# Rework of the aggregation-bank tables and of the scalar engine's evacuate-and-clear path, with address loads moved ahead of use

A Trainium2 kernel in raw Bass, reviewed for correctness before it was run.

## The reference

~~~python
import numpy as np
import jax
import jax.numpy as jnp
def _softmax(x, axis=-1):
    return jax.nn.softmax(x, axis=axis)
def _gelu(x):
    return jax.nn.gelu(x, approximate=True)
def _silu(x):
    return jax.nn.silu(x)
def _sigmoid(x):
    return jax.nn.sigmoid(x)
def _layernorm(x, axis=-1, eps=1e-05):
    m = jnp.mean(x, axis=axis, keepdims=True)
    v = jnp.var(x, axis=axis, keepdims=True)
    return (x - m) / jnp.sqrt(v + eps)
def _scatter_add(tgt, idx, src, axis=0):
    return tgt.at[idx].add(src)
def _segment_sum(src, seg, n):
    return jax.ops.segment_sum(src, seg, n)
kernel_name = 'mk_gnn_ffn_d1_gnn_r8_3f4dca'
def setup_inputs(seed: int=0):
    np.random.seed(seed)
    _w = jnp.asarray
    def _rec_inputs():
        import jax
        import jax.numpy as jnp
        _gk = jax.random.key(seed)
        x = -0.0003713 + 1 * jax.random.normal(jax.random.fold_in(_gk, 1), (6250, 256), jnp.float32)
        src = jax.random.randint(jax.random.fold_in(_gk, 2), (100000,), 0, 6250, jnp.int32)
        dst = jnp.minimum((6250 * jax.random.uniform(jax.random.fold_in(_gk, 3), (100000,)) ** 2.0).astype(jnp.int32), 49999)
        _o = jnp.argsort(dst, stable=True)
        src = src[_o]
        dst = dst[_o]
        return (x, src, dst)
    x, src, dst = _rec_inputs()
    def _L0_gnn_setup():
        import jax, jax.numpy as jnp
        import numpy as np
        N = 6250
        E = 125000
        IN = 256
        H = 4
        D = 64
        OUT = 256
        key = jax.random.key(seed)
        k0, k1, k2, k3, k4 = jax.random.split(key, 5)
        x = jax.random.normal(k0, (N, IN), dtype=jnp.float32)
        edge_index = jax.random.randint(k1, (2, E), 0, N, dtype=jnp.int32)
        W = jax.random.normal(k2, (H, IN, D), dtype=jnp.float32) * 0.05
        attn = jax.random.normal(k3, (H, 2 * D), dtype=jnp.float32) * 0.05
        W_out = jax.random.normal(k4, (H * D, OUT), dtype=jnp.float32) * 0.05
        return {'x': x, 'edge_index': edge_index, 'W': W, 'attn': attn, 'W_out': W_out}
    _L0_gnn_all = _L0_gnn_setup()
    _L0_gnn_in = {k: v for k, v in _L0_gnn_all.items() if k in ('W', 'attn', 'W_out')}
    del _L0_gnn_all
    def _L0_ffn_setup():
        import jax, jax.numpy as jnp
        import numpy as np
        NUM_EXPERTS = 8
        TOP_K = 2
        B, S, D = (8, 1024, 256)
        def _moe(tokens, router_w, w1, b1, w2, b2):
            N = tokens.shape[0]
            E = router_w.shape[0]
            logits = tokens.astype(jnp.float32) @ router_w.astype(jnp.float32).T
            probs = jax.nn.softmax(logits, axis=-1)
            rw, re = jax.lax.top_k(probs, TOP_K)
            if TOP_K > 1:
                rw = rw / jnp.maximum(rw.sum(-1, keepdims=True), 1e-12)
            rw = rw.astype(tokens.dtype)
            combine = jnp.zeros((N, E), tokens.dtype).at[jnp.arange(N)[:, None], re].set(rw)
            out = tokens
            for e in range(E):
                h = jax.nn.gelu(tokens @ w1[e] + b1[e], approximate=False)
                y = h @ w2[e] + b2[e]
                out = out + combine[:, e:e + 1] * y
            return out
        key = jax.random.key(seed)
        ks = jax.random.split(key, 4)
        scale = 1.0 / np.sqrt(D).astype(np.float32)
        return {'input_embeddings': jax.random.normal(ks[0], (B, S, D), jnp.float32), 'router_w': jax.random.normal(ks[1], (NUM_EXPERTS, D), jnp.float32) * scale, 'w1': jax.random.normal(ks[2], (NUM_EXPERTS, D, D), jnp.float32) * scale, 'b1': jnp.zeros((NUM_EXPERTS, D), jnp.float32), 'w2': jax.random.normal(ks[3], (NUM_EXPERTS, D, D), jnp.float32) * scale, 'b2': jnp.zeros((NUM_EXPERTS, D), jnp.float32)}
    _L0_ffn_all = _L0_ffn_setup()
    _L0_ffn_in = {k: v for k, v in _L0_ffn_all.items() if k in ('router_w', 'w1', 'b1', 'w2', 'b2')}
    del _L0_ffn_all
    return {'x': x, 'src': src, 'dst': dst, 'L0_gnn_W': _L0_gnn_in['W'], 'L0_gnn_attn': _L0_gnn_in['attn'], 'L0_gnn_W_out': _L0_gnn_in['W_out'], 'L0_ffn_router_w': _L0_ffn_in['router_w'], 'L0_ffn_w1': _L0_ffn_in['w1'], 'L0_ffn_b1': _L0_ffn_in['b1'], 'L0_ffn_w2': _L0_ffn_in['w2'], 'L0_ffn_b2': _L0_ffn_in['b2']}
def reference(x, src, dst, L0_gnn_W, L0_gnn_attn, L0_gnn_W_out, L0_ffn_router_w, L0_ffn_w1, L0_ffn_b1, L0_ffn_w2, L0_ffn_b2):
    import jax
    import jax.numpy as jnp
    def _L0_gnn_ref(x, edge_index, W, attn, W_out):
        import jax, jax.numpy as jnp
        import numpy as np
        N = 6250
        E = 125000
        IN = 256
        H = 4
        D = 64
        OUT = 256
        src, dst = (edge_index[0], edge_index[1])
        h = jnp.einsum('ni,hid->nhd', x, W)
        h_src = h[src]
        h_dst = h[dst]
        a_src, a_dst = (attn[:, :D], attn[:, D:])
        e = jnp.einsum('ehd,hd->eh', h_src, a_src) + jnp.einsum('ehd,hd->eh', h_dst, a_dst)
        e = jnp.where(e > 0, e, 0.2 * e)
        e_max = jax.ops.segment_max(e, dst, num_segments=N)
        e_stable = jnp.minimum(e - e_max[dst], 20.0)
        alpha = jnp.exp(e_stable)
        alpha_sum = jax.ops.segment_sum(alpha, dst, num_segments=N)
        alpha_norm = alpha / (alpha_sum[dst] + 1e-08)
        msg = alpha_norm[:, :, None] * h_src
        out_h = jax.ops.segment_sum(msg, dst, num_segments=N)
        return out_h.reshape(N, H * D) @ W_out
    def _L0_ffn_ref(input_embeddings, router_w, w1, b1, w2, b2):
        import jax, jax.numpy as jnp
        import numpy as np
        NUM_EXPERTS = 8
        TOP_K = 2
        B, S, D = (8, 1024, 256)
        def _moe(tokens, router_w, w1, b1, w2, b2):
            N = tokens.shape[0]
            E = router_w.shape[0]
            logits = tokens.astype(jnp.float32) @ router_w.astype(jnp.float32).T
            probs = jax.nn.softmax(logits, axis=-1)
            rw, re = jax.lax.top_k(probs, TOP_K)
            if TOP_K > 1:
                rw = rw / jnp.maximum(rw.sum(-1, keepdims=True), 1e-12)
            rw = rw.astype(tokens.dtype)
            combine = jnp.zeros((N, E), tokens.dtype).at[jnp.arange(N)[:, None], re].set(rw)
            out = tokens
            for e in range(E):
                h = jax.nn.gelu(tokens @ w1[e] + b1[e], approximate=False)
                y = h @ w2[e] + b2[e]
                out = out + combine[:, e:e + 1] * y
            return out
        b, s, d = input_embeddings.shape
        tokens = input_embeddings.reshape(b * s, d)
        return _moe(tokens, router_w, w1, b1, w2, b2).reshape(b, s, d)
    edge_index = jnp.stack([src, dst])
    x = x + _L0_gnn_ref(_layernorm(x, axis=-1), edge_index, L0_gnn_W, L0_gnn_attn, L0_gnn_W_out)
    x = x + _L0_ffn_ref(_layernorm(x, axis=-1)[None], L0_ffn_router_w, L0_ffn_w1, L0_ffn_b1, L0_ffn_w2, L0_ffn_b2)[0]
    return x
_drawn_inputs = setup_inputs
def setup_inputs(seed=0):
    import zlib
    import numpy as np
    out = dict(_drawn_inputs(seed))
    spreads = {'L0_ffn_b1': (0.0, 0.328), 'L0_ffn_b2': (0.0, 0.1)}
    factors = {}
    for name, (base, spread) in spreads.items():
        noise = np.random.default_rng([zlib.crc32(name.encode()), seed]).standard_normal(out[name].shape)
        drawn = base * np.exp(spread * noise) if base else spread * noise
        out[name] = jnp.asarray(drawn.astype(out[name].dtype))
    for name, factor in factors.items():
        out[name] = (out[name] * factor).astype(out[name].dtype)
    return out
~~~

## The kernel before

This version passed the check below.

Parts that the change does not touch are left out, as marked.

~~~python
from contextlib import ExitStack
import concourse.bass as bass
from concourse import mybir
F32 = mybir.dt.float32
F32R = mybir.dt.float32r
BF16 = mybir.dt.bfloat16
I32 = mybir.dt.int32
U32 = mybir.dt.uint32
ALU = mybir.AluOpType
ACT = mybir.ActivationFunctionType
AX = mybir.AxisListType.X
ENG = mybir.EngineType
P = 128
BIG = 1.0e30
EPS = 1e-5
Q = 125
BT = 16
def gnn_ffn_kernel(nc, x, src, dst, W, attn, W_out, rw, w1, b1, w2, b2, out):
    N, D = x.shape
    E = src.shape[0]
    H, _, DH = W.shape
    NE = rw.shape[0]
    KC = D // P
    HW = DH + 1
    ROW = H * HW
    WIDE = ROW + H
    NB = N // Q
    CH = 800
    NCH = E // CH
    assert NB * Q == N and NCH * CH == E and NCH <= P and NB <= P
    TILES = (E + (P - 1) * NB) // P
    NBAT = -(-max(TILES, (E + P * NB) // P) // BT)
    NTS = NBAT * BT
    G = -(-(NTS + 1) // P)
    GT = G * P
    QUADS = BT // 4
    RING = 3
    AB = 3
    ZW = BT * H
    OHQ = 4
    GB = 3
    GROUPS = -(-NB // GB)
    size = lambda g: min(GB, NB - g * GB)
    parts = lambda g: [range(0, 2)] + ([range(2, 3)] if size(g) == 3 else [])
    START = 8
    PER = 3 * BT
    most = (E + P * NB) // P
    def tiles_of(g):
        nb = min(NB, (g + 1) * GB)
        return NTS if nb == NB else most * nb // NB
    def internal(name, shape, dt=F32):
        return nc.dram_tensor(name, shape, dt, kind="Internal").ap()
    table = internal("table", (N, ROW))
    dstP = internal("dstP", (E + 131, 1), I32)
    srcP = internal("srcP", (E + P, 1), I32)
    flag_d = internal("flag_d", (GT, P + 1))
    relb_d = internal("relb_d", (GT, P), BF16)
    mask_d = internal("mask_d", (4, GT))
    tab_d = internal("tab_d", (5, GT), I32)
    with ExitStack() as ctx:
        def sb(name, shape, dt=F32):
            return ctx.enter_context(nc.sbuf_tensor(name, shape, dt))
        ident = sb("ident", [P, P])
        wout_sb = sb("wout_sb", [P, KC, D])
        w1h, w1l = (sb(n, [P, NE, KC, D], F32R) for n in ("w1h", "w1l"))
        w2_sb = sb("w2_sb", [P, NE, KC, D])
        b1_sb = sb("b1_sb", [P, NE, KC])
        b2_sb = sb("b2_sb", [NE, D])
# ... lines 69 to 82 left out
        with ExitStack() as st:
            def s1(name, shape, dt=F32):
                return st.enter_context(nc.sbuf_tensor(name, shape, dt))
            def sem(name):
                return st.enter_context(nc.semaphore("p_" + name))
            bank = [st.enter_context(nc.psum_tensor(f"bank{i}", [P, 512], F32)) for i in range(8)]
# ... lines 89 to 95 left out
            CUT = [0, 10, 22, 36, NB]
            NCK = len(CUT) - 1
            HB = 20
            RS = HB // 2
# ... lines 100 to 120 left out
            iota0, iota1, nR, cR, scP, pex, dev, eqR, tR, tN, wR, onesR = (
                s1(n, [P, NB]) for n in ("iota0", "iota1", "nR", "cR", "scP", "pex", "dev", "eqR", "tR", "tN", "wR", "onesR"))
            nI = s1("nI", [P, NB], I32)
            mx, r0, r0b, pr0 = (s1(n, [P, 1]) for n in ("mx", "r0", "r0b", "pr0"))
            rotF = s1("rotF", [P, GROUPS * 4])
            iotaG = s1("iotaG", [P, GROUPS * 4])
            rotB = s1("rotB", [P, GROUPS * 4])
            tauC = s1("tauC", [P, G])
            tauE = s1("tauE", [P, G])
            tau1 = s1("tau1", [P, G])
            le1, le2 = (s1(n, [P, G, NB]) for n in ("le1", "le2"))
            nle, inn, ew, lastT, firstT, e0, jj, jnext, bmod, blk, blkb = (s1(n, [P, G]) for n in ("nle", "inn", "ew", "lastT", "firstT", "e0", "jj", "jnext", "bmod", "blk", "blkb"))
            e0I = s1("e0I", [P, G], I32)
            jI = s1("jI", [P, G], I32)
            win = s1("win", [P, G, P + 2], I32)
            winF = s1("winF", [P, G, P + 2])
            srcW = s1("srcW", [P, G, P], I32)
            srcF = s1("srcF", [P, G, P])
            rel = s1("rel", [P, G, P])
            relb = s1("relb", [P, G, P], BF16)
            flg = s1("flg", [P, G, P + 1])
            drowI = srcW[0:NB].rearrange("p g e -> p (g e)")[:, 0:CH]
            drowF = rel[0:NB].rearrange("p g e -> p (g e)")[:, 0:CH]
            cont, single, contn = (s1(n, [P, G]) for n in ("cont", "single", "contn"))
            vals = s1("vals", [P, G, 9])
            rows = s1("rows", [9, GT])
            rowsI = s1("rowsI", [9, GT], I32)
            padI = s1("padI", [1, 3, P + 2], I32)
            (pads, setup, ident_ok, first_ld, pad_cp, ld_w, ld_a, ld_r, dv, d1, m1, ch_ok, drow_ld, d2, m2, e0_ok, dwin_ld,
             swin_ld, st_ok, sd_in, sd_out, rs_ok, w_ok, ws_ok, at_ok, wc_ok, warm_ok, bn_ok, tr, trc, pr, prc, dN_ok, relT, relTc, srcT, srcTc, valT, valTc, rwT,
             idx_st, sel_ok) = (sem(n) for n in (
                "pads setup ident_ok first_ld pad_cp ld_w ld_a ld_r dv d1 m1 ch_ok drow_ld d2 m2 e0_ok dwin_ld "
                "swin_ld st_ok sd_in sd_out rs_ok w_ok ws_ok at_ok wc_ok warm_ok bn_ok tr trc pr prc dN_ok relT relTc srcT srcTc valT valTc rwT "
                "idx_st sel_ok").split())
            ld_x = [sem(f"ld_x{c}") for c in range(NCK)]
            row_st = [sem(f"row_st{u}") for u in range(RS)]
# ... lines 157 to 159 left out
            SPLIT = 112
# ... lines 161 to 164 left out
            SRCAT, RELAT, ROOT = 40, 46, [7, 19, 27]
            with nc.Block() as block:
                @block.sync
                def _(sp):
# ... lines 169 to 178 left out
                    for m in range(NB // 2):
                        if m == NB // 2 - 1:
                            sp.wait_ge(st_ok, 2)
                            sp.dma_start(relb_d.rearrange("(g q) e -> q g e", q=P), relb[:, :, :]).then_inc(idx_st, 16)
                            sp.wait_ge(st_ok, 3)
                            sp.dma_start(flag_d.rearrange("(g q) e -> q g e", q=P), flg[:, :, :]).then_inc(idx_st, 16)
                        sp.wait_ge(prc, 2 * m + 2)
                        v = 2 * m % HB
                        for lo, hi in ((0, SPLIT), (SPLIT, Q)):
                            sp.dma_start(tv[lo:hi, 2 * m:2 * m + 2, :], hrow[lo:hi, v:v + 2, :]).then_inc(row_st[m % RS], 16)
                    sp.wait_ge(valTc, 2)
                    sp.dma_start(mask_d, rows[0:4, :]).then_inc(idx_st, 16)
                    sp.dma_start(tab_d, rowsI[4:9, :]).then_inc(idx_st, 16)
                    sp.wait_ge(idx_st, 64)
                    for u in range(RS):
                        sp.wait_ge(row_st[u], stores[u])
                @block.gpsimd
                def _(pool):
                    gp = nc.gpsimd
                    imp = dict(allow_small_or_imprecise_dtypes=True)
                    gp.memset(ident[:], 0.0).then_inc(ident_ok, 1)
                    pool.wait_ge(ident_ok, 1)
# ... lines 201 to 212 left out
                    gp.memset(onesR[:], 1.0).then_inc(setup, 1)
                    gp.memset(offR[:, NB:NB + 1], float(E)).then_inc(setup, 1)
                    gp.memset(zc[:], 0.0).then_inc(setup, 1)
                    gp.memset(eps_sb[:], EPS).then_inc(setup, 1)
                    gp.memset(root_[:], -0.5).then_inc(setup, 1)
# ... lines 218 to 220 left out
                    pool.indirect_dma_start(out=drowI[:, :], out_offset=None, in_=dst.rearrange("(c e) -> c e", e=CH),
                                            in_offset=bass.IndirectOffsetOnAxis(ap=chI[:, 0:1], axis=0)).then_inc(drow_ld, 16)
                    pool.wait_ge(e0_ok, 1)
                    pool.wait_ge(pad_cp, 16 * 5)
                    for g in range(G):
                        pool.indirect_dma_start(out=win[:, g, :], out_offset=None, in_=dstP[:, :],
                                                in_offset=bass.IndirectOffsetOnAxis(ap=e0I[:, g:g + 1], axis=0)).then_inc(dwin_ld, 16)
                    for g in range(G):
                        pool.indirect_dma_start(out=srcW[:, g, :], out_offset=None, in_=srcP[:, :],
                                                in_offset=bass.IndirectOffsetOnAxis(ap=e0I[:, g:g + 1], axis=0)).then_inc(swin_ld, 16)
                @block.vector
                def _(dve):
# ... lines 233 to 249 left out
                    v.tensor_copy(selT[:, :].rearrange("p (k h) -> p k h", h=H),
                                  ident[0:H, 0:H].unsqueeze(1).to_broadcast([H, BT, H])).then_inc(sel_ok, 1)
                    dve.wait_ge(setup, 16)
                    dve.wait_ge(m1, 1)
# ... lines 254 to 337 left out
                    variance(3)
                    link(v.tensor_tensor(le2[:, :, :], tB(tN), cB(tau1), ALU.is_equal))
                    link(v.tensor_reduce(lastT[:, :], le2[:, :, :], AX, ALU.add))
                    link(v.tensor_tensor(le2[:, :, :], tB(tR), cB(tauC), ALU.is_equal))
                    link(v.tensor_reduce(firstT[:, :], le2[:, :, :], AX, ALU.add))
                    link(v.tensor_scalar(jj[:, :], nle[:, :], -1.0, None, ALU.add))
                    link(v.tensor_scalar(blk[:, :], jj[:, :], r0[:, 0:1], None, ALU.add))
                    link(v.tensor_scalar(blkb[:, :], blk[:, :], float(NB), -float(NB), ALU.is_ge, ALU.mult))
                    link(v.tensor_tensor(blk[:, :], blk[:, :], blkb[:, :], ALU.add))
                    link(v.tensor_tensor(jnext[:, :], jj[:, :], lastT[:, :], ALU.add))
                    link(v.tensor_scalar(jnext[:, :], jnext[:, :], float(NB - 1), None, ALU.min))
                    for col, a, more in ((4, jj, 0.0), (5, jnext, 1.0), (8, jj, 2.0)):
                        link(v.tensor_scalar(bmod[:, :], a[:, :], more, None, ALU.add))
                        link(v.tensor_scalar(blkb[:, :], bmod[:, :], 171.0, None, ALU.mult))
                        link(v.tensor_copy(jI[:, :], blkb[:, :]))
                        link(v.tensor_scalar(jI[:, :], jI[:, :], 9, None, ALU.arith_shift_right))
                        link(v.tensor_copy(blkb[:, :], jI[:, :]))
                        link(v.scalar_tensor_tensor(blkb[:, :], blkb[:, :], -3.0, bmod[:, :], ALU.mult, ALU.add))
                        link(v.tensor_scalar(vals[:, :, col], blkb[:, :], 512.0, None, ALU.mult))
                    link(v.tensor_scalar(vals[:, :, 6], blk[:, :], float(3 * H), None, ALU.mult))
                    link(v.scalar_tensor_tensor(blkb[:, :], jj[:, :], -float(NB), firstT[:, :], ALU.add, ALU.mult))
                    link(v.tensor_scalar(blkb[:, :], blkb[:, :], float(NB - 1), float(ROW), ALU.add, ALU.mult))
                    link(v.tensor_scalar(vals[:, :, 7], blkb[:, :], 0.0, None, ALU.max))
# ... lines 361 to 388 left out
                    link(v.tensor_tensor(contn[:, :], winF[:, :, P], winF[:, :, P + 1], ALU.is_equal))
                    link(v.tensor_tensor(contn[:, :], contn[:, :], lastT[:, :], ALU.is_gt))
                    link(v.tensor_tensor(contn[:, :], contn[:, :], single[:, :], ALU.mult))
                    link(v.tensor_tensor(single[:, :], single[:, :], cont[:, :], ALU.mult))
                    for k, a in enumerate((cont, single, contn)):
                        link(v.tensor_scalar(vals[:, :, k], a[:, :], BIG, -BIG, ALU.mult, ALU.add))
                    link(v.tensor_copy(vals[:, :, 3], rel[:, :, 0]))
                    dve.sem_inc(st_ok, 1)
                    two_banks((bank[6][:, 0:512], bank[7][:, 0:hi]), relE[:, 0:512], relE[:, 512:GT], relT, 1, relTc)
                    dve.wait_ge(valT, 1)
                    link(v.tensor_copy(rows[:, 0:512], bank[6][0:9, 0:512]))
                    link(v.tensor_copy(rows[:, 512:GT], bank[7][0:9, 0:hi]))
                    dve.sem_inc(valTc, 1)
                    link(v.tensor_copy(rowsI[:, :], rows[:, :]))
                    dve.sem_inc(valTc, 1)
                    dve.wait_ge(rwT, 1)
                    rT = bank[5][:, 256:256 + KC * NE].rearrange("p (k e) -> p k e", k=KC)
                    link(v.tensor_copy(rwh[:, :, :], rT))
                    link(v.tensor_tensor(rwl[:, :, :], rT, rwh[:, :, :], ALU.subtract))
                    dve.wait_ge(dN_ok, NB)
                    d3v = d3[0:Q, :].rearrange("p (b h s) -> p b h s", b=NB, s=3)
# ... lines 410 to 416 left out
                def _(pe):
                    T = nc.tensor
                    pe.wait_ge(ident_ok, 2)
                    pe.wait_ge(setup, 16)
                    pe.wait_ge(d1, 1)
                    T.matmul(bank[5][0:NB, 0:NCH], onesP[0:NCH, 0:NB], diag1[:, :], start=True, stop=True).then_inc(m1, 1)
                    def turn(b):
                        if b in CUT:
# ... lines 425 to 430 left out
                    def product(b):
# ... lines 432 to 437 left out
                        m.then_inc(pr, 1)
                    def turns(a, n, done):
                        for g in range(G):
                            t = T.transpose(bank[6 + g // 4][0:n, g % 4 * P:(g % 4 + 1) * P], a[:, g, :], ident[:])
                        t.then_inc(done, 1)
                    pe.wait_ge(ld_a, 16)
                    T.matmul(bank[7][:, 0:H * 2 * DH], onesP[0:1, :], att1[:, :], start=True, stop=True).then_inc(at_ok, 1)
                    turn(0)
                    turn(1)
# ... lines 447 to 452 left out
                    for b in range(NB):
# ... lines 454 to 456 left out
                        if b == 3:
                            pe.wait_ge(d2, 1)
                            T.matmul(bank[5][:, 128:128 + NB], onesP[0:NB, :], diag2[:, :], start=True, stop=True).then_inc(m2, 1)
                        if b == SRCAT:
                            pe.wait_ge(st_ok, 1)
                            turns(srcF, P, srcT)
                        if b == RELAT:
                            pe.wait_ge(st_ok, 2)
                            pe.wait_ge(srcTc, 2)
                            turns(rel, P, relT)
                        if b == NB - 1:
                            pe.wait_ge(st_ok, 4)
                            pe.wait_ge(relTc, 2)
                            turns(vals, 9, valT)
                            pe.wait_ge(ld_r, 16)
                            for k in range(KC):
                                t = T.transpose(bank[5][:, 256 + k * NE:256 + (k + 1) * NE], rwr[:, k * P:(k + 1) * P], ident[0:NE, 0:NE])
                            t.then_inc(rwT, 1)
                @block.scalar
                def _(act):
                    A = nc.scalar
                    act.dma_start(att1[:, :], attn.rearrange("(o h) d -> o (h d)", o=1)).then_inc(ld_a, 16)
                    for h in range(H):
                        act.dma_start(wraw[:, :, h, :], W[h].rearrange("(k p) d -> p k d", p=P)).then_inc(ld_w, 16)
                    act.dma_start(rwr[:, :], rw).then_inc(ld_r, 16)
                    act.wait_ge(setup, 16)
                    A.activation(warm[:, :], eps_sb[:, :], ACT.Sqrt, bias=zc[:, 0:1]).then_inc(warm_ok, 1)
                    act.wait_ge(ld_w, 16 * H)
                    for k in range(KC):
                        A.copy(wcat[:, k, 0:ROW].rearrange("p (h w) -> p h w", h=H)[:, :, 0:DH], wraw[:, k]).then_inc(wc_ok, 1)
                    def root(c):
                        b0, b1_ = CUT[c], CUT[c + 1]
                        act.wait_ge(sd_in, c + 1)
                        A.activation(sd[0:Q, b0:b1_], var[0:Q, b0:b1_], ACT.Sqrt, bias=eps_sb[0:Q, 0:1]).then_inc(sd_out, 1)
                    def copy_t(b):
                        act.wait_ge(tr, b + 1)
                        if b >= 2:
                            act.wait_ge(pr, b - 1)
                        A.copy(xnT[:, b % 2].rearrange("p k n -> p (k n)"), bank[b % 2][:, 0:KC * Q]).then_inc(trc, 1)
                    def copy_h(b):
                        act.wait_ge(pr, b + 1)
# ... lines 498 to 500 left out
                        if b in CUT:
                            act.wait_ge(rs_ok, CUT.index(b) + 1)
                        A.mul(hrow[0:Q, b % HB, :], bank[2 + b % 3][0:Q, 0:ROW], rstd[0:Q, b:b + 1]).then_inc(prc, 1)
                        A.mul(dN[0:Q, b, :], bank[2 + b % 3][0:Q, ROW:WIDE], rstd[0:Q, b:b + 1]).then_inc(dN_ok, 1)
                    copy_t(0)
                    for b in range(NB):
# ... lines 507 to 513 left out
        with ExitStack() as st:
            def s2(name, shape, dt=F32):
                return st.enter_context(nc.sbuf_tensor(name, shape, dt))
            def sem(name):
                return st.enter_context(nc.semaphore("e_" + name))
            agg_ps = st.enter_context(nc.psum_tensor("agg_ps", [P, AB, 512], F32))
            aggf = agg_ps[:, :, :].rearrange("p b c -> p (b c)")
            kbank, hb0, hb1, ob0, ob1 = (st.enter_context(nc.psum_tensor(n, [P, 512], F32))
# ... lines 522 to 529 left out
            iota_ps = kbank[:, 320:320 + P]
            sc_ps = kbank[:, 480:480 + H]
            rings = [s2(f"ring{r}", [P, BT, ROW]) for r in range(RING)]
            gathered = [sem(f"gathered{r}") for r in range(RING)]
            ring4 = [a[:, :, :].rearrange("p k (h w) -> p k h w", h=H) for a in rings]
            oh = s2("oh", [P, OHQ, 4, P])
            OT = s2("OT", [P, BT * P], BF16)
            flags = s2("flags", [ZW, 2, P + 1])
            masks = s2("masks", [H, 2, 4, BT + 1])
            tabs = s2("tabs", [1, 3, 5, BT], I32)
            dsum, eC, arg = (s2(n, [P, ZW]) for n in ("dsum", "eC", "arg"))
            FR = s2("FR", [ZW, 2 * P])
            Xm = s2("Xm", [ZW, 2, BT])
            EX = s2("EX", [H, 2, 2, BT + 1])
            CC = s2("CC", [H, 2, BT])
            tt_ = s2("tt_", [H, 1])
            DG = s2("DG", [H, H])
            ohF = s2("ohF", [H, P])
            CB = s2("CB", [ZW, 2])
# ... lines 549 to 556 left out
            EVEN = GB * Q + GB * Q % 2
# ... lines 558 to 577 left out
            S = {n: sem(n) for n in (
# ... lines 579 to 587 left out
            WHY = "worked out on the chip from a block number that is at most NB - 1"
            def loads(eng, ap, top_):
                return nc.values_load_multi_w_load_instructions(ap, engines=[eng], min_val=0, max_val=top_,
                                                                skip_runtime_bounds_check_because=WHY)[1]
            FETCHED = 16 * 4
            fetched = lambda b: FETCHED * (b // RING + 1)
            HC = lambda g, e, f: 2 * NE * g + 2 * e + f + 1
            YC = lambda g, e, i: NE * GB * g + size(g) * e + i + 1
            TC = lambda g, part: 2 * g + part + 1
            NC_ = lambda g: GB * g + size(g)
            bytes_of = lambda g: 16 * (GB * (g // 2) + size(g))
            LAST = START + 3 * GROUPS
            def place(it):
                return ((it - START) // 3, (it - START) % 3 * BT) if it >= START - 3 else (None, 0)
            with nc.Block() as block:
                @block.sync
                def _(sp):
                    def fetch(b):
# ... lines 606 to 611 left out
                        if b >= 3:
                            sp.wait_ge(S["agg"], BT * (b - 2))
                            sp.wait_ge(S["ev"], BT * (b - 2) - 1)
                            if b > 3:
                                sp.wait_ge(S["rs"], b - 3)
                        sp.dma_start(OT[:, :], relb_d[t0:t0 + BT, :].rearrange("t e -> (t e)").partition_broadcast(P)).then_inc(fld[r], 16)
                        sp.dma_start(flags[:, b % 2, :], flag_d[t0:t0 + BT, :].unsqueeze(1).to_broadcast([BT, H, P + 1])).then_inc(fld[r], 16)
                        sp.dma_start(masks[:, b % 2], mask_d[:, t0:t0 + BT + 1].partition_broadcast(H)).then_inc(fld[r], 16)
                        sp.dma_start(tabs[0:1, b % 3], tab_d[:, t0:t0 + BT].unsqueeze(0)).then_inc(fld[r], 16)
                    def load_x(g):
                        u = g % 2
# ... lines 623 to 625 left out
                        for i in range(size(g)):
                            sp.dma_start(y[0:Q, u, i, :], x[bass.ds(rows_[i], Q), :]).then_inc(x_ld[u], 16)
                    def store_y(g):
                        u = g % 2
                        sp.wait_ge(S["ya"], YC(g, NE - 1, size(g) - 1))
                        rows_ = loads(ENG.SP, rotI[0:1, g, :], (NB - 1) * Q)
                        for i in range(size(g)):
                            sp.dma_start(out[bass.ds(rows_[i], Q), :], y[0:Q, u, i, :]).then_inc(y_st[u], 16)
                    fetch(0)
                    for it in range(-1, LAST):
# ... lines 636 to 653 left out
                    for u in range(2):
                        sp.wait_ge(y_st[u], bytes_of(GROUPS - 1 if (GROUPS - 1) % 2 == u else GROUPS - 2))
                @block.gpsimd
                def _(pool):
                    gp = nc.gpsimd
                    def gathers(b, q):
                        if b >= RING:
                            pool.wait_ge(S["agg"], BT * (b - RING) + 4 * q + 4)
                        for k in range(4 * q, 4 * q + 4):
                            t = b * BT + k
                            pool.indirect_dma_start(out=rings[b % RING][:, k, :], out_offset=None, in_=table[:, :],
                                                    in_offset=bass.IndirectOffsetOnAxis(ap=srcE[:, t:t + 1], axis=0)).then_inc(gathered[b % RING], 16)
                    def deviations(g):
                        n = size(g)
                        pool.wait_ge(S["va"], g + 1)
                        if g > 0:
                            pool.wait_ge(S["xk"], NC_(g - 1))
                        gp.tensor_tensor(rstd[0:Q, 0:n], mv[0:Q, 0:n, 1], root_[0:Q, 0:1].to_broadcast([Q, n]), ALU.pow).then_inc(S["sq"], 1)
                    for it in range(-RING, LAST):
                        for q in range(QUADS):
# ... lines 674 to 680 left out
                def _(dve):
# ... lines 682 to 692 left out
                    def transposed_onehot(b):
                        dve.wait_ge(fld[b % RING], fetched(b))
                        v.tensor_scalar(OT[:, :], OT[:, :], pid[:, 0:1], None, ALU.is_equal).then_inc(S["otc"], 1)
                    def onehot(b, q):
# ... lines 697 to 700 left out
                        v.tensor_tensor(oh[:, (4 * b + q) % OHQ], iota_ps.unsqueeze(1).to_broadcast([P, 4, P]),
                                        relE[:, t0:t0 + 4].unsqueeze(2).to_broadcast([P, 4, P]), ALU.is_equal).then_inc(S["oh"], 1)
                    def front(b):
                        dve.wait_ge(S["D"], b + 1)
                        link(v.tensor_reduce(dsum[:, :], D_ps.rearrange("p (c s) -> p c s", s=3), AX, ALU.add))
                        dve.wait_ge(gathered[b % RING], 16 * BT * (b // RING + 1))
                        zv = dsum[:, :].rearrange("p (k h) -> p k h", h=H)
                        link(v.tensor_tensor(zv, ring4[b % RING][:, :, :, DH], zv, ALU.add))
# ... lines 709 to 743 left out
                    def rescale(b):
                        dve.wait_ge(S["sc"], b + 1)
                        dve.wait_ge(S["agg"], BT * b)
                        dve.wait_ge(S["zr"], BT * b - 1)
                        a = aggf[:, bass.ds(first["at"], ROW)].rearrange("p (h w) -> p h w", h=H)
                        v.tensor_tensor(a, a, sc[:, :].unsqueeze(2).to_broadcast([P, H, HW]), ALU.mult).then_inc(S["rs"], 1)
                    def message(b, q):
                        if q == 0:
                            dve.wait_ge(S["al"], 2 * (b + 1))
                        m = ring4[b % RING][:, 4 * q:4 * q + 4, :, 0:DH]
                        al = alpha_ps[:, 4 * H * q:4 * H * (q + 1)].rearrange("p (k h) -> p k h", h=H).unsqueeze(3)
                        v.tensor_tensor(m, m, al.to_broadcast([P, 4, H, DH]), ALU.mult).then_inc(S["msg"], 1)
                    def edges(it, k):
                        b = it + 1
# ... lines 758 to 786 left out
                    def divide(g):
                        n, j0 = size(g), g * GB
                        dve.wait_ge(S["ev"], tiles_of(g))
                        link(v.tensor_scalar(den[0:Q, 0:n, :], acc4[0:Q, j0:j0 + n, :, DH], 1e-8, None, ALU.add))
                        link(v.reciprocal(rden[0:Q, 0:n, :], den[0:Q, 0:n, :]))
                        if g > 0:
                            dve.wait_ge(S["tu"], TC(g - 1, 1))
                        v.tensor_tensor(xn[0:Q, 0:n, :].rearrange("p b (h w) -> p b h w", h=H), acc4[0:Q, j0:j0 + n, :, 0:DH],
                                        rden[0:Q, 0:n, :].unsqueeze(3).to_broadcast([Q, n, H, DH]), ALU.mult).then_inc(S["on"], 1)
                    def residual(g, part):
                        u, blocks = g % 2, parts(g)[part]
# ... lines 798 to 838 left out
                    def differences(g):
# ... lines 840 to 842 left out
                        link(v.tensor_tensor(dif[0:Q, 0:n, 0:NE], lg[0:Q, 0:n, :], first.to_broadcast([Q, n, NE]), ALU.subtract))
                        v.tensor_tensor(dif[0:Q, 0:n, NE:NE + 2], top[0:Q, 0:n, 0:2], first.to_broadcast([Q, n, 2]), ALU.subtract).then_inc(S["dif"], 1)
                    def combine(g):
                        u, n = g % 2, size(g)
# ... lines 847 to 945 left out
                def _(pe):
                    T = nc.tensor
                    def d_of_edges(b, half):
                        if half == 0:
                            pe.wait_ge(fld[b % RING], fetched(b))
                            pe.wait_ge(S["otc"], b + 1)
                            if b > 0:
# ... lines 953 to 979 left out
                    def bank_of_tiles(b, h):
                        if h == 0:
                            pe.wait_ge(fld[b % RING], fetched(b))
                        half["at"] = loads(ENG.PE, tabs[0:1, b % 3, 0, 8 * h:8 * h + 8], (AB - 1) * 512)
                    def aggregate(b, k):
# ... lines 985 to 992 left out
                        elif t > 1:
                            pe.wait_ge(S["zr"], t - 1)
                        T.matmul(aggf[:, bass.ds(half["at"][k % 8], ROW)], oh[:, (4 * b + q) % OHQ, k % 4, :], rings[b % RING][:, k, :],
                                 start=False, stop=True, skip_group_check=True).then_inc(S["agg"], 1)
# ... lines 997 to 1026 left out
                    def output(g, e, i):
                        last = size(g) - 1
                        if i == 0:
                            pe.wait_ge(S["gl"], HC(g, e, 1))
                            if e > 0:
                                pe.wait_ge(S["ya"], YC(g, e - 1, 2 if last == 2 else 0))
                            elif g > 0:
                                pe.wait_ge(S["ya"], YC(g - 1, NE - 1, 2))
# ... lines 1035 to 1135 left out
                    for it in range(-1, LAST):
                        p, s0 = place(it)
                        for k in range(BT):
                            edges(it, k)
                            s = s0 + k
                            if p is not None and 0 <= p < GROUPS:
                                experts(p, s)
                            if p is not None and p + 1 < GROUPS:
                                if s // 6 == NE - 1 and s % 6 in (0, 2):
                                    hidden(p + 1, 0, s % 6 // 2)
                                prepare(p + 1, s)
                            ahead(it, k)
                @block.scalar
                def _(act):
                    A = nc.scalar
                    accf = acc[:, :, :].rearrange("p b c -> p (b c)")
                    half = {}
                    def evacuate(b, k):
                        t, h = b * BT + k, k // 8
                        if k == 0:
                            act.wait_ge(fld[b % RING], fetched(b))
                        if k % 8 == 0:
                            part = slice(8 * h, 8 * h + 8)
                            half["zero"] = loads(ENG.Activation, tabs[0:1, b % 3, 1, part], (AB - 1) * 512)
                            half["from"] = loads(ENG.Activation, tabs[0:1, b % 3, 4, part], (AB - 1) * 512)
                            half["to"] = loads(ENG.Activation, tabs[0:1, b % 3, 3, part], (NB - 1) * ROW)
                        if t == 0:
                            act.wait_ge(S["am"], 1)
                        else:
                            act.wait_ge(S["agg"], t)
                            if t > 1:
                                act.wait_ge(S["ev"], t - 1)
                            A.copy(accf[:, bass.ds(half["to"][k % 8], ROW)], aggf[:, bass.ds(half["from"][k % 8], ROW)]).then_inc(S["ev"], 1)
                            act.wait_ge(S["ev"], t)
                            act.wait_ge(S["zr"], t)
                        A.copy(aggf[:, bass.ds(half["zero"][k % 8], ROW)], zc[:, 0:1].to_broadcast([P, ROW])).then_inc(S["zr"], 1)
                    def evacuate_last():
                        act.wait_ge(S["agg"], NTS)
                        act.wait_ge(S["ev"], NTS - 1)
                        A.copy(acc[:, NB - 1, :], agg_ps[:, (NB - 1) % AB, 0:ROW]).then_inc(S["ev"], 1)
                    GELUS = [s for s in range(3 * BT) if s % 6 in (0, 2)]
                    LATE = {26: 2, 42: 2, 44: 1}
                    def table_of_exp():
                        A.activation(warm2[:, :], zc[0:1, 0:1], ACT.Exp).then_inc(S["wm"], 1)
                    def weigh(b):
                        act.wait_ge(S["arg"], b + 1)
# ... lines 1182 to 1184 left out
                        A.activation(alpha_ps, arg[:, :], ACT.Exp).then_inc(S["al"], 1)
                        A.activation(ring4[b % RING][:, :, :, DH], arg[:, :].rearrange("p (k h) -> p k h", h=H), ACT.Exp).then_inc(S["al"], 1)
                        A.activation(sc[:, :], scA[:, :], ACT.Exp).then_inc(S["sc"], 1)
                    def gelu(g, e, f):
# ... lines 1189 to 1195 left out
                    def prepare(g, s):
                        u, n = g % 2, size(g)
                        if s == 11 or (s == 17 and n == 3):
# ... lines 1199 to 1203 left out
                            elif g > 0:
                                act.wait_ge(S["yb"], TC(g - 1, len(parts(g - 1)) - 1))
                            A.copy(oT[:, 0:len(blocks)].rearrange("p b k c -> p (b k c)"), ob1[:, 0:len(blocks) * KC * Q]).then_inc(S["oc"], 1)
                        elif s == 29 or (s == 31 and n == 3):
                            part = 0 if s == 29 else 1
# ... lines 1209 to 1219 left out
                    def high_w1(e):
                        act.wait_ge(ld_w1, 16)
                        A.copy(w1h[:, e, :, :], w1raw[:, e, :, :]).then_inc(S["w1c"], 1)
                    def weights(g):
                        act.wait_ge(S["ct"], g + 1)
                        act.wait_ge(S["pj"], TC(g, len(parts(g)) - 1))
                        A.copy(cT[:, 0:size(g) * Q], ob1[0:NE, 0:size(g) * Q]).then_inc(S["cc"], 1)
                    for it in range(-1, LAST):
                        p, s0 = place(it)
                        for k in range(BT):
# ... lines 1230 to 1233 left out
                            if it == 0 and k >= BT - NE:
                                high_w1(k - BT + NE)
                            elif it == NBAT and k == 0:
                                evacuate_last()
                            if k == 9 and it + 1 < NBAT and p is not None:
                                table_of_exp()
                            if k == 10 and it + 1 < NBAT:
                                weigh(it + 1)
                            if p is None:
                                continue
                            s = s0 + k
                            if p + 1 < GROUPS:
                                prepare(p + 1, s)
                            if s == 1 and 0 <= p < GROUPS:
                                weights(p)
                            for at in GELUS:
                                if at + LATE.get(at, 0) == s:
                                    e, f = at // 6 + 1, at % 6 // 2
                                    if e < NE and 0 <= p < GROUPS:
                                        gelu(p, e, f)
                                    elif e == NE and p + 1 < GROUPS:
                                        gelu(p + 1, 0, f)
_INS = ['x', 'src', 'dst', 'L0_gnn_W', 'L0_gnn_attn', 'L0_gnn_W_out', 'L0_ffn_router_w', 'L0_ffn_w1', 'L0_ffn_b1', 'L0_ffn_w2', 'L0_ffn_b2']
_OUTS = [((6250, 256), 'float32')]
def kernel(**inputs):
    import numpy as _np
    import concourse.bacc as _bacc
    from concourse import mybir as _mybir
    from concourse.bass_utils import run_bass_kernel_spmd as _run
    nc = _bacc.Bacc("TRN2", target_bir_lowering=False, num_devices=1)
    arrays, args = {}, []
    for name in _INS:
        a = _np.ascontiguousarray(inputs[name])
        arrays[f"in_{name}_dram"] = a
        args.append(nc.dram_tensor(f"in_{name}_dram", a.shape, _mybir.dt.from_np(a.dtype), kind="ExternalInput").ap())
    for i, (shape, dtype) in enumerate(_OUTS):
        dt = _mybir.dt.from_np(_np.dtype(dtype))
        args.append(nc.dram_tensor(f"out_{i}_dram", shape, dt, kind="ExternalOutput").ap())
# ... lines 1272 to 1276 left out
~~~

## The change

The per-tile table of bank addresses drops from five columns to four. A tile now evacuates the bank of the block before its own and clears that same bank, so one address serves both the copy and the zeroing. The scalar engine also reads its addresses a few steps before the half batch that needs them, so the register loads no longer stand at the head of each group of eight tiles. The three-bank rotation, the semaphores and the row table keep their meaning.

~~~diff
--- before.py
+++ after.py
@@ -55,9 +55,9 @@
     srcP = internal("srcP", (E + P, 1), I32)
     flag_d = internal("flag_d", (GT, P + 1))
     relb_d = internal("relb_d", (GT, P), BF16)
     mask_d = internal("mask_d", (4, GT))
-    tab_d = internal("tab_d", (5, GT), I32)
+    tab_d = internal("tab_d", (4, GT), I32)
     with ExitStack() as ctx:
         def sb(name, shape, dt=F32):
             return ctx.enter_context(nc.sbuf_tensor(name, shape, dt))
         ident = sb("ident", [P, P])
@@ -128,9 +128,9 @@
             tauC = s1("tauC", [P, G])
             tauE = s1("tauE", [P, G])
             tau1 = s1("tau1", [P, G])
             le1, le2 = (s1(n, [P, G, NB]) for n in ("le1", "le2"))
-            nle, inn, ew, lastT, firstT, e0, jj, jnext, bmod, blk, blkb = (s1(n, [P, G]) for n in ("nle", "inn", "ew", "lastT", "firstT", "e0", "jj", "jnext", "bmod", "blk", "blkb"))
+            nle, inn, ew, lastT, firstT, e0, jj, bmod, blk, blkb = (s1(n, [P, G]) for n in ("nle", "inn", "ew", "lastT", "firstT", "e0", "jj", "bmod", "blk", "blkb"))
             e0I = s1("e0I", [P, G], I32)
             jI = s1("jI", [P, G], I32)
             win = s1("win", [P, G, P + 2], I32)
             winF = s1("winF", [P, G, P + 2])
@@ -141,11 +141,11 @@
             flg = s1("flg", [P, G, P + 1])
             drowI = srcW[0:NB].rearrange("p g e -> p (g e)")[:, 0:CH]
             drowF = rel[0:NB].rearrange("p g e -> p (g e)")[:, 0:CH]
             cont, single, contn = (s1(n, [P, G]) for n in ("cont", "single", "contn"))
-            vals = s1("vals", [P, G, 9])
-            rows = s1("rows", [9, GT])
-            rowsI = s1("rowsI", [9, GT], I32)
+            vals = s1("vals", [P, G, 8])
+            rows = s1("rows", [8, GT])
+            rowsI = s1("rowsI", [8, GT], I32)
             padI = s1("padI", [1, 3, P + 2], I32)
             (pads, setup, ident_ok, first_ld, pad_cp, ld_w, ld_a, ld_r, dv, d1, m1, ch_ok, drow_ld, d2, m2, e0_ok, dwin_ld,
              swin_ld, st_ok, sd_in, sd_out, rs_ok, w_ok, ws_ok, at_ok, wc_ok, warm_ok, bn_ok, tr, trc, pr, prc, dN_ok, relT, relTc, srcT, srcTc, valT, valTc, rwT,
              idx_st, sel_ok) = (sem(n) for n in (
@@ -187,9 +187,9 @@
                         for lo, hi in ((0, SPLIT), (SPLIT, Q)):
                             sp.dma_start(tv[lo:hi, 2 * m:2 * m + 2, :], hrow[lo:hi, v:v + 2, :]).then_inc(row_st[m % RS], 16)
                     sp.wait_ge(valTc, 2)
                     sp.dma_start(mask_d, rows[0:4, :]).then_inc(idx_st, 16)
-                    sp.dma_start(tab_d, rowsI[4:9, :]).then_inc(idx_st, 16)
+                    sp.dma_start(tab_d, rowsI[4:8, :]).then_inc(idx_st, 16)
                     sp.wait_ge(idx_st, 64)
                     for u in range(RS):
                         sp.wait_ge(row_st[u], stores[u])
                 @block.gpsimd
@@ -343,11 +343,9 @@
                     link(v.tensor_scalar(jj[:, :], nle[:, :], -1.0, None, ALU.add))
                     link(v.tensor_scalar(blk[:, :], jj[:, :], r0[:, 0:1], None, ALU.add))
                     link(v.tensor_scalar(blkb[:, :], blk[:, :], float(NB), -float(NB), ALU.is_ge, ALU.mult))
                     link(v.tensor_tensor(blk[:, :], blk[:, :], blkb[:, :], ALU.add))
-                    link(v.tensor_tensor(jnext[:, :], jj[:, :], lastT[:, :], ALU.add))
-                    link(v.tensor_scalar(jnext[:, :], jnext[:, :], float(NB - 1), None, ALU.min))
-                    for col, a, more in ((4, jj, 0.0), (5, jnext, 1.0), (8, jj, 2.0)):
+                    for col, a, more in ((4, jj, 0.0), (5, jj, 2.0)):
                         link(v.tensor_scalar(bmod[:, :], a[:, :], more, None, ALU.add))
                         link(v.tensor_scalar(blkb[:, :], bmod[:, :], 171.0, None, ALU.mult))
                         link(v.tensor_copy(jI[:, :], blkb[:, :]))
                         link(v.tensor_scalar(jI[:, :], jI[:, :], 9, None, ALU.arith_shift_right))
@@ -395,10 +393,10 @@
                     link(v.tensor_copy(vals[:, :, 3], rel[:, :, 0]))
                     dve.sem_inc(st_ok, 1)
                     two_banks((bank[6][:, 0:512], bank[7][:, 0:hi]), relE[:, 0:512], relE[:, 512:GT], relT, 1, relTc)
                     dve.wait_ge(valT, 1)
-                    link(v.tensor_copy(rows[:, 0:512], bank[6][0:9, 0:512]))
-                    link(v.tensor_copy(rows[:, 512:GT], bank[7][0:9, 0:hi]))
+                    link(v.tensor_copy(rows[:, 0:512], bank[6][0:8, 0:512]))
+                    link(v.tensor_copy(rows[:, 512:GT], bank[7][0:8, 0:hi]))
                     dve.sem_inc(valTc, 1)
                     link(v.tensor_copy(rowsI[:, :], rows[:, :]))
                     dve.sem_inc(valTc, 1)
                     dve.wait_ge(rwT, 1)
@@ -466,9 +464,9 @@
                             turns(rel, P, relT)
                         if b == NB - 1:
                             pe.wait_ge(st_ok, 4)
                             pe.wait_ge(relTc, 2)
-                            turns(vals, 9, valT)
+                            turns(vals, 8, valT)
                             pe.wait_ge(ld_r, 16)
                             for k in range(KC):
                                 t = T.transpose(bank[5][:, 256 + k * NE:256 + (k + 1) * NE], rwr[:, k * P:(k + 1) * P], ident[0:NE, 0:NE])
                             t.then_inc(rwT, 1)
@@ -535,9 +533,9 @@
             oh = s2("oh", [P, OHQ, 4, P])
             OT = s2("OT", [P, BT * P], BF16)
             flags = s2("flags", [ZW, 2, P + 1])
             masks = s2("masks", [H, 2, 4, BT + 1])
-            tabs = s2("tabs", [1, 3, 5, BT], I32)
+            tabs = s2("tabs", [1, 3, 4, BT], I32)
             dsum, eC, arg = (s2(n, [P, ZW]) for n in ("dsum", "eC", "arg"))
             FR = s2("FR", [ZW, 2 * P])
             Xm = s2("Xm", [ZW, 2, BT])
             EX = s2("EX", [H, 2, 2, BT + 1])
@@ -1148,28 +1146,33 @@
                 @block.scalar
                 def _(act):
                     A = nc.scalar
                     accf = acc[:, :, :].rearrange("p b c -> p (b c)")
-                    half = {}
+                    closed, row_of = {}, {}
+                    def addresses(it, k):
+                        b, h = (it, 1) if k < 8 else (it + 1, 0)
+                        if not 0 <= b < NBAT:
+                            return
+                        if k == 11:
+                            act.wait_ge(fld[b % RING], fetched(b))
+                        part = slice(8 * h, 8 * h + 8)
+                        if k in (5, 11):
+                            row_of[h] = loads(ENG.Activation, tabs[0:1, b % 3, 3, part], (NB - 1) * ROW)
+                        elif k in (7, 15):
+                            closed[h] = loads(ENG.Activation, tabs[0:1, b % 3, 1, part], (AB - 1) * 512)
                     def evacuate(b, k):
                         t, h = b * BT + k, k // 8
-                        if k == 0:
-                            act.wait_ge(fld[b % RING], fetched(b))
-                        if k % 8 == 0:
-                            part = slice(8 * h, 8 * h + 8)
-                            half["zero"] = loads(ENG.Activation, tabs[0:1, b % 3, 1, part], (AB - 1) * 512)
-                            half["from"] = loads(ENG.Activation, tabs[0:1, b % 3, 4, part], (AB - 1) * 512)
-                            half["to"] = loads(ENG.Activation, tabs[0:1, b % 3, 3, part], (NB - 1) * ROW)
+                        bank_ = aggf[:, bass.ds(closed[h][k % 8], ROW)]
                         if t == 0:
                             act.wait_ge(S["am"], 1)
                         else:
                             act.wait_ge(S["agg"], t)
                             if t > 1:
                                 act.wait_ge(S["ev"], t - 1)
-                            A.copy(accf[:, bass.ds(half["to"][k % 8], ROW)], aggf[:, bass.ds(half["from"][k % 8], ROW)]).then_inc(S["ev"], 1)
+                            A.copy(accf[:, bass.ds(row_of[h][k % 8], ROW)], bank_).then_inc(S["ev"], 1)
                             act.wait_ge(S["ev"], t)
                             act.wait_ge(S["zr"], t)
-                        A.copy(aggf[:, bass.ds(half["zero"][k % 8], ROW)], zc[:, 0:1].to_broadcast([P, ROW])).then_inc(S["zr"], 1)
+                        A.copy(bank_, zc[:, 0:1].to_broadcast([P, ROW])).then_inc(S["zr"], 1)
                     def evacuate_last():
                         act.wait_ge(S["agg"], NTS)
                         act.wait_ge(S["ev"], NTS - 1)
                         A.copy(acc[:, NB - 1, :], agg_ps[:, (NB - 1) % AB, 0:ROW]).then_inc(S["ev"], 1)
@@ -1239,8 +1242,9 @@
                                 table_of_exp()
                             if k == 10 and it + 1 < NBAT:
                                 weigh(it + 1)
                             if p is None:
+                                addresses(it, k)
                                 continue
                             s = s0 + k
                             if p + 1 < GROUPS:
                                 prepare(p + 1, s)
@@ -1252,8 +1256,9 @@
                                     if e < NE and 0 <= p < GROUPS:
                                         gelu(p, e, f)
                                     elif e == NE and p + 1 < GROUPS:
                                         gelu(p + 1, 0, f)
+                            addresses(it, k)
 _INS = ['x', 'src', 'dst', 'L0_gnn_W', 'L0_gnn_attn', 'L0_gnn_W_out', 'L0_ffn_router_w', 'L0_ffn_w1', 'L0_ffn_b1', 'L0_ffn_w2', 'L0_ffn_b2']
 _OUTS = [((6250, 256), 'float32')]
 def kernel(**inputs):
     import numpy as _np
~~~

## The check

The check is the build for the chip, then a run in the instruction-level simulator with its race detector on. The run must end, and the outputs must be finite and agree with the reference within bounds. The ways it can end:

A. it passes
B. a data race: two accesses to the same memory (SBUF, PSUM or DRAM) that nothing orders, a PSUM bank conflict among them
C. a semaphore race: a wait that different increments can meet, or an increment or clear that is not ordered with a wait and can change what the wait sees
D. deadlock or hang: instructions wait on each other for ever, whether the build finds the cycle, the simulator stops, or the run times out
E. NaN or inf turns up in an output or on the way
F. wrong values: finite, but they differ from the reference by more than the check allows
G. a read of memory that was never written or still holds another tile's data, or an access out of bounds
H. the build refuses the kernel: no space, an operand or instruction that the hardware rules do not allow, or a check of the builder such as low-precision accumulation
I. the chip stops the program with an error

## The review, before the run

**Table layout.** `vals` has 8 columns: 0–3 masks and rel, 4 = `jj % 3`, 5 = `(jj + 2) % 3`, 6 = block, 7 = row. `rowsI[4:8]` maps to `tabs` indices 0..3. The scalar engine reads index 1 (closed bank) and 3 (row), and PE still reads 0. The shapes `[4, GT]` and `[1, 3, 4, BT]` agree. Every visible `jnext` use is gone. `171*x >> 9` is exact for x up to 51. Safe.

**Prefetch coverage.** At `it = -1`, k = 11 waits `fld[0]` and loads `row_of[0]`; k = 15 loads `closed[0]`. At `it = 0`, k = 5 and 7 load half 1, after which k = 8 uses it. `closed[h]` is reloaded only after `evacuate(it, 7)` or `(it, 15)`. `row_of[1]` and `row_of[0]` are separate entries, so early loads overwrite nothing in use. Both the `p is None` path and the normal path call `addresses`. At most 24 values are live, as before.

**Reuse of `tabs`.** Loads now happen earlier, so `fetch(b)` behind `S["ev"] >= BT*(b-2)-1` still follows them. The wait at k = 11 comes after `weigh(it + 1)` at k = 10. That already needs batch `it + 1` through `arg`, so no new cycle appears. Safe.

**PE against the clear.** Bank `jj % 3` is last cleared by the last tile of block `jj-2`, at most tile t0-2 when block `jj` begins at t0. PE waits `S["zr"] >= t - 1`, which covers tiles 0..t0-2. While the scalar engine works on tile t, PE can reach only t+1, in bank `jj` or `jj+1`; the closed bank is `jj-1`. No PE collision.

**Rescale.** It touches bank `jj` of tile BT·b and waits `zr >= BT*b - 1`. Tile BT·b-1 clears bank `jj-1` or `jj-2`. Safe.

**Initial zero.** Bank 1 is no longer cleared before block 1, so it relies on the start-up fill behind `S["am"]`. That fill is out of view. The old code already copied bank 2 at tile 1 before clearing it, which suggests the fill covers all three banks.

**Scalar engine against itself.** This is the place that deserves the least trust. In the old code, tile t-1 cleared bank `jj+1` of tile t's block: either `jj+1` directly, or `(jj-1)+2` when t-1 was the last tile of its block. Tile t then copied bank `jj+2`. These were never the same bank, so the copy needed no order behind the previous clear.

Now, whenever t-1 and t lie in one block, `A.copy(bank_, zc...)` of tile t-1 writes the bank that `A.copy(accf[...], bank_)` of tile t reads. The waits ahead of that read are `S["agg"] >= t` and `S["ev"] >= t - 1`.

- The clear of tile t-1 is increment number t of `zr`. The wait `act.wait_ge(S["zr"], t)` comes only after the copy.
- `agg >= t` means PE finished tile t-1, which itself waited only `zr >= t - 2`.
- `ev >= t - 1` is the copy that stands before that clear.

Nothing therefore orders the write before the read. Tile 1 shows it concretely: tile 0 clears bank 2, then tile 1 waits only `agg >= 1` and reads bank 2. With the drawn `dst`, even the sparsest block has about 1000 edges, or 8 tiles, so almost every tile has this pair.

Program order on one engine is not enough here. The code guards its own scalar-to-scalar pairs by semaphore (`ev >= t - 1`, `ev >= t`, `zr >= t`), and the Trainium skill page on VectorE's perf modes reports stale same-engine reads without a semaphore.

The raced data lands in row `NB - 1`, which `evacuate_last` overwrites. A first tile reads a bank not cleared by the tile before it. Values would therefore agree, and the fault would show only in the race detector. Moving the `zr >= t` wait above the copy would close it.

**Chances.** A 13%, B 78%, C 1%, D 2%, E 1%, F 2%, G 2%, H 1%, I 0%.

Forecast: B

## The result

The version failed with a data race.

~~~text
RaceCondition: Single-core race (core 0)
READ(agg_ps) without proper synchronization with prior op WRITE(agg_ps) which is Activation instruction #167, but this READ is only synchronized with Activation instructions through #165.
Prior Instruction I-30608 : ACT TensorCopy out=[dt.float32@agg_ps_set:R[Activation_tmp_30611][[1536, 128], [1, 260]]] in=[dt.float32@zc_set:[[1, 128], [0, 260]]]  update:S[e_zr]++1
Current Instruction I-30614 : ACT TensorCopy out=[dt.float32@acc_set:R[Activation_tmp_30621][[13000, 128], [1, 260]]] in=[dt.float32@agg_ps_set:R[Activation_tmp_30617][[1536, 128], [1, 260]]]  update:S[e_ev]++1
~~~

## The repair

A later version passed the same check. Against the failing version:

~~~diff
--- before.py
+++ after.py
@@ -1162,21 +1162,21 @@
                     def evacuate(b, k):
                         t, h = b * BT + k, k // 8
                         bank_ = aggf[:, bass.ds(closed[h][k % 8], ROW)]
                         if t == 0:
                             act.wait_ge(S["am"], 1)
                         else:
                             act.wait_ge(S["agg"], t)
                             if t > 1:
                                 act.wait_ge(S["ev"], t - 1)
+                            act.wait_ge(S["zr"], t)
                             A.copy(accf[:, bass.ds(row_of[h][k % 8], ROW)], bank_).then_inc(S["ev"], 1)
                             act.wait_ge(S["ev"], t)
-                            act.wait_ge(S["zr"], t)
                         A.copy(bank_, zc[:, 0:1].to_broadcast([P, ROW])).then_inc(S["zr"], 1)
                     def evacuate_last():
                         act.wait_ge(S["agg"], NTS)
                         act.wait_ge(S["ev"], NTS - 1)
                         A.copy(acc[:, NB - 1, :], agg_ps[:, (NB - 1) % AB, 0:ROW]).then_inc(S["ev"], 1)
                     GELUS = [s for s in range(3 * BT) if s % 6 in (0, 2)]
                     LATE = {26: 2, 42: 2, 44: 1}
                     def table_of_exp():
                         A.activation(warm2[:, :], zc[0:1, 0:1], ACT.Exp).then_inc(S["wm"], 1)
~~~

## Why

The change merged two bank addresses into one. Before it, tile t copied out of `half["from"]` and cleared `half["zero"]`. After it, both use `bank_ = aggf[:, bass.ds(closed[h][k % 8], ROW)]`, whose table column is `(jj + 2) % 3`, the bank of the block before the tile's own.

In the old table the clear at tile t-1 went to bank `(jnext + 1) % 3`. The value `jnext` at tile t-1 is the block of tile t, so with j for the block of tile t the clear hit bank (j + 1) % 3. The copy at tile t read bank (j + 2) % 3. Those two banks always differ.

In the new table, when tiles t-1 and t lie in one block, both name bank (j + 2) % 3. Tile t-1 ends by writing it with `A.copy(bank_, zc[:, 0:1].to_broadcast([P, ROW])).then_inc(S["zr"], 1)`. Tile t then reads the same 260 columns with `A.copy(accf[:, bass.ds(row_of[h][k % 8], ROW)], bank_).then_inc(S["ev"], 1)`. This is the pair in the message: the prior instruction writes `agg_ps` from `zc_set` and updates `S[e_zr]`, and the current one reads `agg_ps` into `acc_set` and updates `S[e_ev]`.

The waits before that read do not reach the write.
- Each tile adds one to `zr`, starting at tile 0, so the clear of tile t-1 is increment t.
- `act.wait_ge(S["agg"], t)` needs the matmul of tile t-1, which waited only for `zr` at t-2.
- `act.wait_ge(S["ev"], t - 1)` is met by the copy that stands before the clear of tile t-1.
- `act.wait_ge(S["zr"], t)` covers it, but it stands after the read.

The waits in `evacuate` were in this same order in the version that passed. Only the addresses changed, so the order was sufficient as long as the two banks differed.

The repair moves `act.wait_ge(S["zr"], t)` above the copy. The read then starts only after increment t, the clear of tile t-1. This cures the missing order and does not merely quiet the checker.

The clear of tile t keeps its protection. The moved wait still precedes it in the stream, and `act.wait_ge(S["ev"], t)` still holds it behind the copy of its own tile. The move cannot block, because the awaited increment belongs to an instruction earlier on the same engine.

The four-column table shapes, the `vals` and `rows` sizes and the `addresses` prefetch stand unchanged in the version that passed. They are not part of the fault, except that the merged column is what makes the two banks equal. That version also cleared the same bank it copied, so relying on the start-up fill for the first banks was sound under this check.

The message names no tile and does not say what the numbers #165 and #167 count. They fit a count of ScalarE instructions without waits and register loads: six DMA starts and 157 copies, multiplications and activations in the first block, three activations in `weigh(0)` (the second `al` one being 165), then the clear of tile 0 as 167. That points to the copy of tile 1, but parts of the stream are left out of the print, so it is not settled. How the output values would have come out in the failing version was not run.

## On a chip

By the printed code, probably only the checker objects: the raced copy belongs to a tile that does not open a block, so its row address is `NB - 1` times `ROW`, and `evacuate_last` overwrites that row before `divide` of the last group passes `S["ev"]`. The stale read itself may be real: the Trainium skill's page "VectorE: DVE Perf Modes" reports stale same-engine reads without a semaphore on VectorE and for a ScalarE accumulator output read as the next instruction's scale, but a ScalarE write and read of PSUM is not among its cases. No run on a chip is shown.

## The review in hindsight

The review was right, in both the letter and the pair of instructions. The deciding step was comparing the bank cleared at tile t-1 with the bank copied at tile t, before and after the change: "These were never the same bank, so the copy needed no order behind the previous clear." It then counted the clear of tile t-1 as increment t of `zr` and found that wait below the copy. It also refused to take program order on one engine as enough.

It named the repair that later passed: "Moving the `zr >= t` wait above the copy would close it." Its worry about the start-up fill was left open, and the passing version closed it.

Two statements go beyond what the run shows. Tile 1 is a valid example from the code, and the numbers in the message fit it, but the message does not name a tile. "Values would therefore agree" is an argument from the row table and was not run.

## What to carry to other kernels

When a change makes two addresses into one, list again every pair of accesses that used to miss each other by address, across neighbouring trips as well as within one. For each new overlap, find the wait that stands before the later access and count which increment it needs; a wait with the right value placed one instruction too late orders nothing for that access. Order of issue on one engine did not satisfy the race detector here, even though both instructions sat in the same ScalarE stream.
